# A change to a kernel

A Trainium2 kernel in raw Bass. Each change is traced through the code before it is run; then its result is given, and at the end why.

## The inputs

From the reference program:

~~~python
kernel_name = 'mk_flamingo_gated_d1_seqx_r4_a84ed0'
~~~

The reference program's inputs, by name, type and shape:

~~~text
x: float32 [1, 2048, 256]
ctx_768: float32 [1, 1601, 192]
g_xattn: float32 [1]
g_ffn: float32 [1]
L0_xattn_Wq: float32 [256, 256]
L0_xattn_bq: float32 [256]
L0_xattn_Wk: float32 [192, 256]
L0_xattn_bk: float32 [256]
L0_xattn_Wv: float32 [192, 256]
L0_xattn_bv: float32 [256]
L0_xattn_W1: float32 [256, 512]
L0_xattn_b1: float32 [512]
L0_xattn_W2: float32 [512, 256]
L0_xattn_b2: float32 [256]
L0_ffn_Wg: float32 [256, 16]
L0_ffn_bg: float32 [16]
L0_ffn_w1: float32 [16, 256, 256]
L0_ffn_b1: float32 [16, 1]
L0_ffn_w2: float32 [16, 256, 256]
L0_ffn_b2: float32 [16, 1]
L0_ffn_w3: float32 [16, 256, 256]
L0_ffn_b3: float32 [16, 1]
~~~

## The kernel

This version passes the check below. Parts that the changes do not touch are left out, as marked.

~~~python
import concourse.bass as bass
from concourse import mybir
from contextlib import ExitStack
F32, BF16, U32, I32 = mybir.dt.float32, mybir.dt.bfloat16, mybir.dt.uint32, mybir.dt.int32
ALU, ACT, AX = mybir.AluOpType, mybir.ActivationFunctionType, mybir.AxisListType
T, D, C, S = 2048, 256, 192, 1601
H, DH = 16, 16
FF = 2 * D
EX, TOP = 16, 64
EPS = 1e-5
SCALE = 1.0 / DH ** 0.5
QB = 512
NB = T // QB
HG = 4
NG = H // HG
STEPS = NB * NG
# ... lines 17 to 23 stand in the diff
ACH = QT * QCHUNKS
LEAD = 1
# ... lines 26 to 31 stand in the diff
DVE_SPLITS = 5
STORES = {"k": 1, "q": 3}
# ... lines 34 to 43 left out
    return sorted(units, key=lambda u: u[0])
def spare_bank_order():
    order = [("neg", 0)]
    for n in range(STEPS):
        order += [("neg", n + 1) if u == "neg" else (u, n // NG - 1) for _, u in plan(n)]
    order += [(u, NB - 1) for _, u in MLP_UNITS + LN_UNITS]
# ... lines 50 to 55 stand in the diff
    def after(self, k):
        return Step(self.n0 + k, self.r)
    def count(self, per_step, plus=0):
        const = per_step * self.n0 + plus
        return const if self.r is None else self.r * (per_step * NG) + const
    def use(self, unit):
        k = ORDER[(unit, self.n0 if unit == "neg" else self.n0 // NG)]
        return k if self.r is None else self.r * USES_PER_BLOCK + k
    def block(self, plus=0, scale=1):
        const = (self.n0 // NG + plus) * scale
        return const if self.r is None else self.r * scale + const
    def halves(self, scale):
        const = self.n0 // 2 * scale
        return const if self.r is None else self.r * (NG // 2 * scale) + const
def wait(eng, sem, value):
    if not isinstance(value, int) or value > 0:
        eng.wait_ge(sem, value)
# ... lines 73 to 80 left out
def row_max_chunks(n0):
    out = []
    for q in range(QT):
        ahead, t = 1 + (q + LEAD) // QT, (q + LEAD) % QT
# ... lines 85 to 91 stand in the diff
            return es.enter_context(nc.sbuf_tensor(name, shape, dt))
        def pb(name, shape, dt):
            return es.enter_context(nc.psum_tensor(name, shape, dt))
        def sem(name):
            return es.enter_context(nc.semaphore(name))
# ... lines 97 to 111 stand in the diff
        xn_tv = xn_t[:, :].rearrange("p (k n) -> p k n", k=2)
        hidden = xn_t[:, 0:4 * QB].rearrange("p (m n) -> p m n", m=4)
        att_t = xn_t[:, 4 * QB:6 * QB].rearrange("p (k n) -> p k n", k=2)
        xn2_t = xn_t[:, 6 * QB:8 * QB].rearrange("p (k n) -> p k n", k=2)
        ctx_sb = sb("ctx_sb", [128, 2, S], F32)
        logits = ctx_sb[0:EX, :, :].rearrange("p k s -> p (k s)")[:, 0:T]
        wq_sb = sb("wq_sb", [128, 2, D], F32)
        wk_sb = sb("wk_sb", [CH, 2, D], F32)
        wv_sb = sb("wv_sb", [CH + 1, 2, D], F32)
        bqk = sb("bqk", [128, 2, 2], F32)
        w1_sb = sb("w1_sb", [128, 2, FF], F32)
        b1_sb = sb("b1_sb", [128, 4], F32)
        w2_sb = sb("w2_sb", [128, 4, D], F32)
        b2_sb = sb("b2_sb", [128, D], F32)
        wg_sb = sb("wg_sb", [128, 2, EX], F32)
        bg_sb = sb("bg_sb", [EX, 1], F32)
        eb_sb = sb("eb_sb", [128, 3, EX // 2], F32)
        gate_in = sb("gate_in", [128, 2], F32)
        gate = sb("gate", [128, 2], F32)
        eps = sb("eps", [128, 1], F32)
        ident = sb("ident", [128, 128], F32)
        spread = sb("spread", [128, 2, 128], F32)
# ... lines 134 to 142 left out
        rden = sb("rden", [128, QB], F32)
        pv_raw = sb("pv_raw", [128, 2, QB], F32)
        cmax = sb("cmax", [128, 2, HG * QT * 4], F32)
# ... lines 146 to 152 left out
        SPLIT = ([split_bufs(p_flat[:, i * 2 * QB * 2:(i * 2 + 2) * 2 * QB]) for i in range(2)],
                 [split_bufs(split_g[:, i, :]) for i in range(2)])
        q_scr = [dram(f"q_scr{m}", [6, 128, T], BF16) for m in range(2)]
        k_scr = [dram(f"k_scr{m}", [3, 128, S], BF16) for m in range(2)]
        xn2_scr = dram("xn2_scr", [T, D], F32)
        logit_scr = dram("logit_scr", [EX, T], F32)
        cand_scr = dram("cand_scr", [128, TOP], F32)
        cand_id_scr = dram("cand_id_scr", [128 * TOP, 1], U32)
# ... lines 161 to 185 stand in the diff
        neg_split, neg_rows = sem("neg_split"), sem("neg_rows")
        scores_ready, exp_done, pv_done, pv_out = (
            sem("scores_ready"), sem("exp_done"), sem("pv_done"), sem("pv_out"))
        att_moved, rden_ready = [sem(f"att_moved{i}") for i in range(2)], sem("rden_ready")
        x2_stored, xn2_stored, logit_stored = sem("x2_stored"), sem("xn2_stored"), sem("logit_stored")
# ... lines 191 to 209 left out
        h_out = xn_t[:, 8 * D:16 * D].rearrange("p (a n) -> p a n", a=EX // 2)
        y_out = x_in[:, EX // 2:EX, :]
        w_in = [sem(f"w_in{l}") for l in range(3)]
# ... lines 213 to 221 left out
        x_gathered = [sem(f"x_gathered{a}") for a in range(EX // 2)]
        t_filled, t_free, l_filled, l_free = sem("t_filled"), sem("t_free"), sem("l_filled"), sem("l_free")
        scattered = sem("scattered")
        chunk_off = small[:, 0:1]
        exp_off = small[0:EX, 1:2]
        neg_top = small[0:EX, 2:3]
# ... lines 228 to 264 stand in the diff
                else:
                    for j, (lo, hi) in enumerate(((0, 3), (3, 5), (5, 6))):
# ... lines 267 to 288 stand in the diff
                if s.g == 0 and s.n0 >= NG:
                    wait(sp, spare_free, Step(s.n0 - NG, s.r).use("bc1") + 1)
# ... lines 291 to 296 left out
            def store_x2(b):
                wait(sp, spare_free, b.use("w2_3") + 1)
                sp.dma_start(out[bass.ds(b.block(scale=QB), QB), :].rearrange("(t p) d -> p t d", p=128),
                             x2[:, :, :]).then_inc(x2_stored, 16)
            def store_xn2(b):
                wait(sp, ln_out, b.block(1, QT) + NB * QT)
                sp.dma_start(xn2_scr[bass.ds(b.block(scale=QB), QB), :].rearrange("(t p) d -> p t d", p=128),
                             xn2[:, :, :]).then_inc(xn2_stored, 16)
            def store_logits(b):
                wait(sp, spare_free, b.use("lg") + 1)
                sp.dma_start(logit_scr[:, bass.ds(b.block(scale=QB), QB)],
                             logits[:, bass.ds(b.block(scale=QB), QB)]).then_inc(logit_stored, 16)
# ... lines 309 to 327 stand in the diff
                prev = Step(s.n0 - NG, s.r)
# ... lines 329 to 335 stand in the diff
                    store_logits(prev)
                if s.n0 + 1 < STEPS:
                    put_neg(s.after(1))
# ... lines 339 to 354 stand in the diff
            sp.wait_ge(cand_ready, 25)
            sp.dma_start(cand_scr, cand[:, :]).then_inc(cand_stored, 16)
# ... lines 357 to 373 left out
            sp.wait_ge(token_stored, 16)
            sp.dma_start(token_exp[:, :], token_scr.rearrange("a (h j) -> j (a h)", h=2), allow_slow_non_contiguous=True
# ... lines 376 to 399 stand in the diff
                full, rest, parts = SPLIT[1][i % 2]
# ... lines 401 to 409 stand in the diff
                split(c)
            pool.wait_ge(b2_scaled, 1)
# ... lines 412 to 432 left out
            for e in range(EX):
# ... lines 434 to 439 left out
                pool.indirect_dma_start(out, bass.IndirectOffsetOnAxis(token_exp[:, e:e + 1], 0),
                                        y_out[r0:r0 + TOP, a, :], None, compute_op=ALU.add,
                                        bounds_check=T - 1).then_inc(scattered, 16)
# ... lines 443 to 450 stand in the diff
                tiles = slice(b * QT, (b + 1) * QT)
                act.activation(std[:, tiles], moments[:, tiles, 1], ACT.Sqrt, bias=eps[:, :]).then_inc(ln_std, 1)
            def transposed_x(b):
                for k in range(2):
                    act.wait_ge(xt_filled, 2 * b + k + 1)
                    act.activation(xn_tv[:, k, b * QB:(b + 1) * QB], (ps_m if k == 0 else ps_v)[:, :],
                                   ACT.Copy).then_inc(xt_free, 1)
            def projected(c):
                kind, m, c0, n = PROJ[c]
                eng, i = SPLITS_OF(c)
                full, _, parts = SPLIT[eng][i % 2]
# ... lines 462 to 487 stand in the diff
                elif what == "xt":
# ... lines 489 to 497 stand in the diff
                    act.activation(hidden[:, m, :], ps_m[:, :], ACT.Relu,
                                   bias=b1_sb[:, m:m + 1]).then_inc(spare_free, 1)
                elif name.startswith("tr"):
                    wait(act, spare_filled, b.use(name) + 1)
                    act.activation(xn2_t[:, int(name[2]), :], ps_m[:, :], ACT.Copy).then_inc(spare_free, 1)
# ... lines 503 to 509 left out
            def pv_copy(s):
# ... lines 511 to 513 left out
                act.activation(pv_raw[:, s.g % 2, :], ps_v[:, :], ACT.Copy).then_inc(pv_out, 1)
            def step(s):
                units = dict()
                for kt, name in plan(s.n0):
# ... lines 518 to 530 stand in the diff
                    if kt == 1 and s.n0 > NG and s.g == 1:
                        router_std(Step(s.n0 - NG, s.r))
# ... lines 533 to 548 left out
            act.activation(weight[:, :], top_v[:, :], ACT.Exp, bias=neg_top).then_inc(top_exp, 1)
            for g in range(2):
                for l in range(2):
                    for a4 in range(HALF):
# ... lines 553 to 559 stand in the diff
                    act.wait_ge(l_free, q + 1)
        @block.vector
        def _(dve):
            dve.memset(eps[:, :], EPS).then_inc(eps_ready, 1)
# ... lines 564 to 578 left out
            def split(c):
                kind, m, c0, n = PROJ[c]
                full, rest, parts = SPLIT[0][c % 2]
                dve.wait_ge(part1_ready, c + 1)
                dve.tensor_tensor(out=rest[:, 0:n], in0=full[:, 0:n], in1=parts[:, 0, 0:n],
                                  op=ALU.subtract).then_inc(split_v, 1)
                dve.wait_ge(split_v, 3 * c + 1)
                dve.tensor_copy(parts[:, 1, 0:n], rest[:, 0:n]).then_inc(split_v, 1)
                dve.wait_ge(split_v, 3 * c + 2)
                dve.tensor_tensor(out=parts[:, 2, 0:n], in0=rest[:, 0:n], in1=parts[:, 1, 0:n],
                                  op=ALU.subtract).then_inc(split_v, 1)
            def x_moments(b):
                dve.wait_ge(x_loaded[b], 16)
                moments_of(x_in[:, b * QT:(b + 1) * QT, :], QT * b, QT * b)
            def x_normal(b):
                if b:
# ... lines 595 to 617 stand in the diff
                if s.n0 >= 2:
                    wait(dve, spare_filled, Step(s.n0 - 2, s.r).use("neg") + 1)
# ... lines 620 to 622 left out
            def neg_to_parts(s):
# ... lines 624 to 628 left out
                dve.tensor_tensor(out=neg_rest[:, :], in0=ps_m[0:HG * QT, 0:128], in1=neg_parts[:, 0, :],
                                  op=ALU.subtract).then_inc(spare_free, 1)
                wait(dve, spare_free, s.use("neg") + 1)
                dve.tensor_copy(neg_parts[:, 1, :], neg_rest[:, :]).then_inc(neg_split, 1)
                wait(dve, neg_split, s.count(3, 2))
                dve.tensor_tensor(out=neg_parts[:, 2, :], in0=neg_rest[:, :], in1=neg_parts[:, 1, :],
# ... lines 635 to 640 stand in the diff
                    k = int(name[2])
                    wait(dve, spare_filled, b.use(name) + 1)
                    dve.tensor_tensor(out=att_t[:, k, :], in0=ps_m[:, :], in1=att_raw[:, k, :],
                                      op=ALU.mult).then_inc(spare_free, 1)
# ... lines 645 to 693 left out
            for what, i in PROLOGUE_DVE:
                if what == "xt":
                    x_normal(i)
                else:
                    q, h = i
                    for c in range(4):
                        row_max(Step(q // QT), q % QT, h, c)
# ... lines 701 to 706 stand in the diff
            for _, name in MLP_UNITS:
# ... lines 708 to 752 left out
            for g in range(2):
# ... lines 754 to 762 left out
                for a4 in range(HALF):
                    a = g * HALF + a4
                    q = (g * 3 + 2) * HALF + a4
# ... lines 766 to 785 stand in the diff
                pe.wait_ge(ln_out, QT * (b + 1))
                for k in range(2):
                    if b:
                        pe.wait_ge(xt_free, 2 * b + k - 1)
                    for t in range(QT):
                        last = pe.transpose((ps_m if k == 0 else ps_v)[:, t * 128:(t + 1) * 128],
                                            xn2[:, t, k * 128:(k + 1) * 128], ident[:, :])
# ... lines 793 to 818 stand in the diff
                    wait(pe, spare_free, s.use("neg"))
                else:
                    pe.wait_ge(xt_free, 2 * NB)
# ... lines 822 to 830 stand in the diff
                    last = pe.matmul(ps_m[:, :], spread[:, int(name[2]), :], rden[:, :], start=True, stop=True)
                elif name.startswith("w1_"):
                    m = int(name[3])
                    for k in range(2):
                        last = pe.matmul(ps_m[:, :], w1_sb[:, k, m * 128:(m + 1) * 128], att_t[:, k, :],
# ... lines 836 to 841 left out
                elif name.startswith("tr"):
                    k = int(name[2])
                    wait(pe, ln_out, b.block(1, QT) + NB * QT)
                    for t in range(QT):
                        last = pe.transpose(ps_m[:, t * 128:(t + 1) * 128], xn2[:, t, k * 128:(k + 1) * 128],
                                            ident[:, :])
                elif name == "lg":
                    for k in range(2):
                        last = pe.matmul(ps_m[0:EX, :], wg_sb[:, k, :], xn2_t[:, k, :], start=k == 0, stop=k == 1)
# ... lines 851 to 863 stand in the diff
                todo = iter(chunks)
# ... lines 865 to 867 left out
                        break
# ... lines 869 to 883 stand in the diff
                    elif s.n0:
                        times_v(s.after(-1), KT - 1)
                    for at, name in plan(s.n0):
                        if at == kt:
# ... lines 888 to 894 stand in the diff
                        pe.wait_ge(q_in, 16)
                    project(i)
                elif what == "xt":
# ... lines 898 to 905 stand in the diff
                    for c in range(4):
# ... lines 907 to 915 stand in the diff
            for _, name in MLP_UNITS + LN_UNITS:
                unit(past, name)
            pe.wait_ge(spare_free, len(ORDER))
            for g in range(2):
                for l in range(3):
                    for a4 in range(HALF):
# ... lines 922 to 931 left out
                        for k in range(2):
                            last = pe.transpose(ps_t[a4][:, k * 128:(k + 1) * 128],
                                                src[:, k * 128:(k + 1) * 128], ident[:, :])
                        last.then_inc(t_filled, 1)
                    for a4 in range(HALF):
# ... lines 937 to 949 stand in the diff
def prologue_order():
    order = [("proj", c) for c in range(4)] + [("xt", 0), ("proj", 4)] + [("proj", c) for c in range(5, 9)]
    rest = [("proj", 9), ("xt", 1), ("proj", 10), ("proj", 11), ("xt", 2), ("proj", 12), ("proj", 13),
# ... lines 953 to 960 left out
    order = [u for u in PROLOGUE if u[0] == "max" or u[0] == "xt" and u[1]]
    for b in range(1, NB):
        at = order.index(("xt", b))
# ... lines 964 to 966 left out
PROLOGUE_DVE = prologue_order_dve()
# ... lines 968 to 973 stand in the diff
    def d_major(a):
        a = np.asarray(a)
# ... lines 976 to 982 stand in the diff
        "bqk": np.stack([rows(d_major(L0_xattn_bq), 2), rows(d_major(L0_xattn_bk), 2)], axis=1),
# ... lines 984 to 1000 left out
    nc = bacc.Bacc("TRN2", target_bir_lowering=False, num_devices=1)
# ... lines 1002 to 1008 stand in the diff
    return result.results[0]["out"]
~~~

## The check

Each version is built for the chip and then run in the instruction-level simulator with its race detector on. The run must end, and the outputs must be finite and agree with the reference within bounds. A version can fail by a data race, a semaphore race, a deadlock, NaN or inf, wrong values, a read of memory that it has not written, or a refusal by the build. The simulator fills memory that was never written with NaN and refuses most reads of bytes that still belong to an earlier tile.

## Change 1, to the kernel above

~~~diff
--- before.py
+++ after.py
@@ -17,7 +17,8 @@
 QT = QB // 128
 KT = -(-S // 128)
 KLAST = S - (KT - 1) * 128
-PAIRS = 2 * KT
+TILES = HG * KT
+RING = 3
 KC = -(-S // 4)
 CHUNKS = [(c * KC, min(KC, S - c * KC)) for c in range(4)]
 QCHUNKS = HG * 4
@@ -26,6 +27,10 @@
 PARTS = 3 * DH * 2
 HM = 8
 CH = C // 2
+K_WORDS, Q_WORDS, V_WORDS = HG * S // 2, HG * QB // 2, KT * HG * (DH + 1)
+GROUP_WORDS = K_WORDS + Q_WORDS + V_WORDS
+EXPERT_WORDS = 2 * D
+FIT = [0, 0, 2 * GROUP_WORDS // EXPERT_WORDS, 3 * GROUP_WORDS // EXPERT_WORDS, 3 * EX]
 PROJ = ([("k", 0, c, n) for c, n in CHUNKS] + [("q", 0, 0, QB)] + [("k", 1, c, n) for c, n in CHUNKS]
         + [("q", 1, 0, QB)] + [("q", m, b * QB, QB) for b in range(1, NB) for m in (0, 1)])
 NPROJ = len(PROJ)
@@ -50,6 +55,13 @@
     return {key: k for k, key in enumerate(order)}
 ORDER = spare_bank_order()
 USES_PER_BLOCK = NG + len(MLP_UNITS) + len(LN_UNITS)
+def expert_dmas(layer):
+    cuts = sorted({4 * k for k in range(3 * EX // 4)} | {f for f in FIT if f < 3 * EX})
+    return sum(layer * EX <= c < (layer + 1) * EX for c in cuts)
+def ring_wait(j, per_step):
+    if j >= RING:
+        return j - RING + 1
+    return max(k for k in range(per_step) if k % RING == j) + 1 - per_step
 class Step:
     def __init__(self, n0, r=None):
         self.n0, self.r, self.g = n0, r, n0 % NG
@@ -85,7 +97,7 @@
         if n0 + ahead < STEPS:
             out += [(ahead, t, h, c) for h in range(HG) for c in range(4)]
     return out
-def flamingo(nc, x, ctx_t, wq, b_qk, wk, wv, bv, w1, b1, w2, b2, wg, bg, gates, ew, eb, out):
+def flamingo(nc, ident_c, spread_c, ones_c, ones_row, x, ctx_t, wq, b_qk, wk, wv, bv, w1, b1, w2, b2, wg, bg, gates, ew, eb, out):
     es = ExitStack()
     with es:
         def sb(name, shape, dt):
@@ -97,15 +109,16 @@
         def dram(name, shape, dt):
             return nc.dram_tensor(name, shape, dt, kind="Internal").ap()
         region = sb("region", [128, 3 * EX * 2 * D], F32)
-        used = [0]
-        def carve(words):
-            used[0] += words
-            return region[:, used[0] - words:used[0]]
-        k_rows = carve(H * S // 2).bitcast(BF16).rearrange("p (h s) -> p h s", h=H)
-        q_rows = carve(H * QB // 2).bitcast(BF16).rearrange("p (g h n) -> p g h n", g=NG, h=HG)
-        v_cols = carve(KT * H * (DH + 1)).rearrange("p (k h d) -> p k h d", k=KT, h=H)
-        p_flat = carve(4 * 2 * QB)
-        probs = p_flat.rearrange("p (s b n) -> p s b n", s=4, b=2)
+        k_rows, q_rows, v_cols = [], [], []
+        for g in range(NG):
+            at = g * GROUP_WORDS
+            k_rows.append(region[:, at:at + K_WORDS].bitcast(BF16).rearrange("p (h s) -> p h s", h=HG))
+            at += K_WORDS
+            q_rows.append(region[:, at:at + Q_WORDS].bitcast(BF16).rearrange("p (h n) -> p h n", h=HG))
+            at += Q_WORDS
+            v_cols.append(region[:, at:at + V_WORDS].rearrange("p (k h d) -> p k h d", k=KT, h=HG))
+        p_flat = region[:, NG * GROUP_WORDS:NG * GROUP_WORDS + 2 * HG * QB]
+        probs = p_flat.rearrange("p (s h n) -> p s h n", s=2, h=HG)
         w_exp = region[:, :].rearrange("p (l e k o) -> p l e k o", l=3, e=EX, k=2)
         x_in = sb("x_in", [128, T // 128, D], F32)
         xn_t = sb("xn_t", [128, 2 * T], F32)
@@ -161,25 +174,24 @@
         place_scr = dram("place_scr", [EX, TOP], U32)
         weight_scr = dram("weight_scr", [EX, TOP], F32)
         token_scr = dram("token_scr", [EX // 2, 128], U32)
-        ps_s = pb("ps_s", [128, 4, 512], F32)
-        ps_a = pb("ps_a", [128, 2, 512], F32)
+        ps_s = pb("ps_s", [128, RING, 512], F32)
+        ps_a = pb("ps_a", [128, RING, 512], F32)
         ps_v = pb("ps_v", [128, 512], F32)
         ps_m = pb("ps_m", [128, 512], F32)
         ctx_in, x_loaded, q_in, v_in, mlp_in = sem("ctx_in"), [sem(f"x_loaded{b}") for b in range(NB)], \
             sem("q_in"), sem("v_in"), sem("mlp_in")
-        v_bias_rows = sem("v_bias_rows")
         gates_in, gates_ready = sem("gates_in"), sem("gates_ready")
-        eps_ready, ident_zero, ident_ready, spread_zero, spread_ready = (
-            sem("eps_ready"), sem("ident_zero"), sem("ident_ready"), sem("spread_zero"), sem("spread_ready"))
-        ones_rows, v_ones, rden_zero = sem("ones_rows"), sem("v_ones"), sem("rden_zero")
+        eps_ready, ident_in, ones_in, v_ones, rden_zero = (
+            sem("eps_ready"), sem("ident_in"), sem("ones_in"), sem("v_ones"), sem("rden_zero"))
         b2_scaled, x_biased = sem("b2_scaled"), sem("x_biased")
         ln_stat, ln_mean, ln_std, ln_rstd, ln_out = (
             sem("ln_stat"), sem("ln_mean"), sem("ln_std"), sem("ln_rstd"), sem("ln_out"))
         xt_filled, xt_free = sem("xt_filled"), sem("xt_free")
         proj_filled, proj_free, part1_ready = sem("proj_filled"), sem("proj_free"), sem("part1_ready")
+        part2_ready = sem("part2_ready")
         split_v, split_g_s = sem("split_v"), sem("split_g_s")
         stored = [sem(f"stored{c}") for c in range(NPROJ)]
-        k_relaid = [sem(f"k_relaid{m}") for m in range(2)]
+        k_relaid = [sem(f"k_relaid{g}") for g in range(NG)]
         q_loaded = [sem(f"q_loaded{g}") for g in range(NG)]
         a_filled, a_free, neg_ready = sem("a_filled"), sem("a_free"), sem("neg_ready")
         spare_filled, spare_free = sem("spare_filled"), sem("spare_free")
@@ -228,37 +240,54 @@
         exp_sum = small[0:EX, 3:4]
         exp_rsum = small[0:EX, 4:5]
         ps_t = [ps_a[:, 0, :], ps_a[:, 1, :], ps_v[:, :], ps_m[:, :]]
+        ps_l = [ps_s[:, 0, :], ps_s[:, 1, :], ps_s[:, 2, :], ps_a[:, 2, :]]
+        tail_banks = [ps_m[:, :], ps_a[:, 0, :], ps_a[:, 1, :], ps_a[:, 2, :]]
         HALF = EX // 4
         block = es.enter_context(nc.Block())
         SPLITS_OF = lambda c: (0, c) if c < DVE_SPLITS else (1, c - DVE_SPLITS)
         NEG_DMAS, ATT_DMAS = 3 * 16, (HG + 1) * 16
+        def bank(s, name):
+            return ps_m[:, :] if s.n0 < STEPS else tail_banks[int(name[-1]) if name != "lg" else 0]
+        def first_of(name):
+            return name[:-1] + "0" if name != "lg" else name
         @block.sync
         def _(sp):
             for k in range(2):
                 sp.dma_start(ctx_sb[0:CH, k, :], ctx_t[k * CH:(k + 1) * CH, :]).then_inc(ctx_in, 16)
-            sp.dma_start(wk_sb[:, :, :], wk.rearrange("(k p) o -> p k o", k=2)).then_inc(ctx_in, 16)
-            sp.dma_start(bqk[:, :, :], b_qk).then_inc(ctx_in, 16)
-            for b in range(NB):
+                if k == 0:
+                    sp.dma_start(wk_sb[:, :, :], wk.rearrange("(k p) o -> p k o", k=2)).then_inc(ctx_in, 16)
+            def load_x(b):
                 sp.dma_start(x_in[:, b * QT:(b + 1) * QT, :],
                              x[b * QB:(b + 1) * QB, :].rearrange("(t p) d -> p t d", p=128)
                              ).then_inc(x_loaded[b], 16)
-                if b == 0:
-                    sp.dma_start(wq_sb[:, :, :], wq.rearrange("(k p) o -> p k o", k=2)).then_inc(q_in, 16)
-                    sp.dma_start(gate_in[:, :], gates).then_inc(gates_in, 16)
-            sp.dma_start(wv_sb[0:CH, :, :], wv.rearrange("(k p) o -> p k o", k=2)).then_inc(v_in, 16)
-            sp.dma_start(wv_sb[CH:CH + 1, 1, :], bv).then_inc(v_in, 16)
-            sp.dma_start(b2_sb[:, :], b2).then_inc(mlp_in, 16)
-            sp.dma_start(w1_sb[:, :, :], w1.rearrange("(k p) o -> p k o", k=2)).then_inc(mlp_in, 16)
-            sp.dma_start(b1_sb[:, :], b1).then_inc(mlp_in, 16)
-            sp.dma_start(w2_sb[:, :, :], w2.rearrange("(k p) o -> p k o", k=4)).then_inc(mlp_in, 16)
-            sp.dma_start(wg_sb[:, :, :], wg.rearrange("(k p) o -> p k o", k=2)).then_inc(mlp_in, 16)
-            sp.dma_start(bg_sb[:, :], bg).then_inc(mlp_in, 16)
-            sp.dma_start(eb_sb[:, :, :], eb).then_inc(mlp_in, 16)
+            load_x(0)
+            sp.dma_start(ident[:, :], ident_c).then_inc(ident_in, 16)
+            sp.dma_start(gate_in[:, :], gates).then_inc(gates_in, 16)
+            sp.dma_start(bqk[:, :, :], b_qk).then_inc(ctx_in, 16)
+            sp.dma_start(wq_sb[:, :, :], wq.rearrange("(k p) o -> p k o", k=2)).then_inc(q_in, 16)
+            load_x(1)
+            def load_later():
+                load_x(2)
+                load_x(3)
+                for g in range(NG):
+                    sp.dma_start(k_rows[g][PARTS:PARTS + 3, :, :].rearrange("p h s -> p (h s)"), ones_c
+                                 ).then_inc(ones_in, 16)
+                sp.dma_start(wv_sb[0:CH, :, :], wv.rearrange("(k p) o -> p k o", k=2)).then_inc(v_in, 16)
+                sp.dma_start(wv_sb[CH:CH + 1, 1, :], bv).then_inc(v_in, 16)
+                sp.dma_start(ctx_sb[CH:CH + 1, 1, :], ones_row).then_inc(v_in, 16)
+                sp.dma_start(spread[:, :, :], spread_c).then_inc(mlp_in, 16)
+                sp.dma_start(b2_sb[:, :], b2).then_inc(mlp_in, 16)
+                sp.dma_start(w1_sb[:, :, :], w1.rearrange("(k p) o -> p k o", k=2)).then_inc(mlp_in, 16)
+                sp.dma_start(b1_sb[:, :], b1).then_inc(mlp_in, 16)
+                sp.dma_start(w2_sb[:, :, :], w2.rearrange("(k p) o -> p k o", k=4)).then_inc(mlp_in, 16)
+                sp.dma_start(wg_sb[:, :, :], wg.rearrange("(k p) o -> p k o", k=2)).then_inc(mlp_in, 16)
+                sp.dma_start(bg_sb[:, :], bg).then_inc(mlp_in, 16)
+                sp.dma_start(eb_sb[:, :, :], eb).then_inc(mlp_in, 16)
             def store(c):
                 kind, m, c0, n = PROJ[c]
                 eng, i = SPLITS_OF(c)
                 parts = SPLIT[eng][i % 2][2]
-                sp.wait_ge((split_v, split_g_s)[eng], 3 * (i + 1))
+                sp.wait_ge((split_v, split_g_s)[eng], (3, 2)[eng] * (i + 1))
                 if kind == "k":
                     sp.dma_start(k_scr[m][:, :, c0:c0 + n].rearrange("j p n -> p j n"),
                                  parts[:, :, 0:n]).then_inc(stored[c], 16)
@@ -267,22 +296,24 @@
                         sp.dma_start(q_scr[m][lo:hi, :, c0:c0 + n].rearrange("j p n -> p j n"),
                                      parts[:, j:j + 1, 0:n].broadcast_to([128, hi - lo, n])
                                      ).then_inc(stored[c], 16)
-            def relay_k(c):
-                _, m, c0, n = PROJ[c]
-                sp.wait_ge(stored[c], 16)
-                for row, parts in ((0, 3), (3, 2), (5, 1)):
-                    sp.dma_start(k_rows[row * DH:(row + parts) * DH, m * HM:(m + 1) * HM, c0:c0 + n],
-                                 k_scr[m][0:parts, :, c0:c0 + n].rearrange("j (d h) n -> (j d) h n", h=HM)
-                                 ).then_inc(k_relaid[m], 16)
+            def relay_k(m):
+                for c in range(NPROJ):
+                    if PROJ[c][:2] == ("k", m):
+                        sp.wait_ge(stored[c], 16)
+                for g in range(2):
+                    for row, parts in ((0, 3), (3, 2), (5, 1)):
+                        src = k_scr[m][0:parts, :, :].rearrange("j (d h) n -> (j d) h n", h=HM)
+                        sp.dma_start(k_rows[2 * m + g][row * DH:(row + parts) * DH, :, :],
+                                     src[:, g * HG:(g + 1) * HG, :]).then_inc(k_relaid[2 * m + g], 16)
             def load_q(s):
                 m, h0 = s.g * HG // HM, s.g * HG % HM
-                sp.dma_start(q_rows[0:PARTS, s.g, :, :],
+                sp.dma_start(q_rows[s.g][0:PARTS, :, :],
                              q_scr[m].rearrange("j (d h) n -> (j d) h n", h=HM)
                              [:, h0:h0 + HG, bass.ds(s.block(scale=QB), QB)]).then_inc(q_loaded[s.g], 16)
             def put_neg(s):
                 sp.wait_ge(neg_split, s.count(3, 3))
                 for j in range(3):
-                    sp.dma_start(q_rows[PARTS + j:PARTS + j + 1, s.g, :, :].rearrange("p h n -> p (h n)"),
+                    sp.dma_start(q_rows[s.g][PARTS + j:PARTS + j + 1, :, :].rearrange("p h n -> p (h n)"),
                                  neg_parts[:, j, :]).then_inc(neg_rows, 16)
             def move_attention(s):
                 wait(sp, pv_out, s.count(1, 1))
@@ -309,19 +340,32 @@
             first_second_half = next(c for c in range(NPROJ) if PROJ[c][:2] == ("q", 1))
             for c in range(first_second_half + 1):
                 store(c)
-                if c and PROJ[c - 1][0] == "k":
-                    relay_k(c - 1)
-                if PROJ[c][0] == "q":
+                if PROJ[c + 1][0] == "q":
+                    relay_k(PROJ[c][1])
+                if c == 4:
                     sp.wait_ge(stored[c], 48)
-                    if PROJ[c][1] == 0:
-                        load_q(Step(0))
-                        load_q(Step(1))
+                    load_q(Step(0))
+                    load_q(Step(1))
+                    load_later()
+            sp.wait_ge(stored[first_second_half], 48)
             for c in range(first_second_half + 1, NPROJ):
                 store(c)
             put_neg(Step(0))
+            def load_experts(groups, upto):
+                for u in range(FIT[groups], FIT[upto]):
+                    l, e = u // EX, u % EX
+                    if u == FIT[groups] or e == 0 or e % 4 == 0:
+                        n = min(4 - e % 4, FIT[upto] - u)
+                        sp.dma_start(w_exp[:, l, e:e + n, :, :].rearrange("p e k o -> p (e k) o"),
+                                     ew[l][e:e + n, :, :].rearrange("e (k p) o -> p (e k) o", k=2)
+                                     ).then_inc(w_in[l], 16)
             def step(s):
                 if s.n0 >= 1:
                     move_attention(s.after(-1))
+                if s.n0 == STEPS - 2:
+                    load_experts(0, 2)
+                if s.n0 == STEPS - 1:
+                    load_experts(2, 3)
                 if s.n0 == 1:
                     for c in range(first_second_half + 1, NPROJ):
                         sp.wait_ge(stored[c], 48)
@@ -329,7 +373,7 @@
                 if s.n0 > NG and s.g == 1:
                     store_x2(prev)
                 if s.n0 + 2 < STEPS:
-                    wait(sp, scores_ready, s.count(PAIRS, -PAIRS))
+                    wait(sp, scores_ready, s.count(TILES, -TILES))
                     load_q(s.after(2))
                 if s.n0 > NG and s.g == 1:
                     store_xn2(prev)
@@ -339,16 +383,10 @@
             run_steps(sp, step)
             last = Step(STEPS - 1)
             move_attention(last)
-            sp.wait_ge(pv_done, KT * STEPS)
-            for l in range(3):
-                for k in range(2):
-                    sp.dma_start(w_exp[:, l, :, k, :],
-                                 ew[l][:, k * 128:(k + 1) * 128, :].rearrange("e p o -> p e o")
-                                 ).then_inc(w_in[l], 16)
-                if l == 0:
-                    store_x2(last)
-                    store_xn2(last)
-                    store_logits(last)
+            load_experts(3, 4)
+            store_x2(last)
+            store_xn2(last)
+            store_logits(last)
             sp.wait_ge(logit_stored, 16 * NB)
             sp.dma_start(chunk_logits[:, :], logit_scr.rearrange("e (c n) -> (e c) n", c=8)
                          ).then_inc(chunk_in, 16)
@@ -376,24 +414,6 @@
                          ).then_inc(token_exp_in, 16)
         @block.gpsimd
         def _(pool):
-            pool.memset(ident[:, :], 0.0).then_inc(ident_zero, 1)
-            pool.wait_ge(ident_zero, 1)
-            pool.affine_select(out=ident[:, :], in_=ident[:, :], compare_op=ALU.not_equal, fill=1.0, base=0,
-                               pattern=[[-1, 128]], channel_multiplier=1).then_inc(ident_ready, 1)
-            pool.wait_ge(ident_ready, 1)
-            pool.memset(k_rows[PARTS:PARTS + 3, :, :], 1.0).then_inc(ones_rows, 1)
-            pool.wait_ge(ones_rows, 1)
-            pool.memset(ctx_sb[CH:CH + 1, 1, :], 1.0).then_inc(v_bias_rows, 1)
-            pool.wait_ge(v_bias_rows, 1)
-            pool.memset(v_cols[:, :, :, :], 1.0).then_inc(v_ones, 1)
-            pool.memset(spread[:, :, :], 0.0).then_inc(spread_zero, 1)
-            pool.wait_ge(spread_zero, 1)
-            pool.affine_select(out=spread[:, :, :].rearrange("p k (h d) -> p k h d", d=DH),
-                               in_=spread[:, :, :].rearrange("p k (h d) -> p k h d", d=DH),
-                               compare_op=ALU.not_equal, fill=1.0, base=0,
-                               pattern=[[-HM, 2], [-1, HM], [0, DH]], channel_multiplier=1
-                               ).then_inc(spread_ready, 1)
-            pool.memset(rden[:, :], 0.0).then_inc(rden_zero, 1)
             def split(c):
                 kind, m, c0, n = PROJ[c]
                 i = c - DVE_SPLITS
@@ -401,9 +421,7 @@
                 pool.wait_ge(part1_ready, c + 1)
                 pool.tensor_tensor(out=rest[:, 0:n], in0=full[:, 0:n], in1=parts[:, 0, 0:n],
                                    op=ALU.subtract).then_inc(split_g_s, 1)
-                pool.wait_ge(split_g_s, 3 * i + 1)
-                pool.tensor_copy(parts[:, 1, 0:n], rest[:, 0:n]).then_inc(split_g_s, 1)
-                pool.wait_ge(split_g_s, 3 * i + 2)
+                pool.wait_ge(part2_ready, i + 1)
                 pool.tensor_tensor(out=parts[:, 2, 0:n], in0=rest[:, 0:n], in1=parts[:, 1, 0:n],
                                    op=ALU.subtract).then_inc(split_g_s, 1)
             for c in range(DVE_SPLITS, NPROJ):
@@ -443,8 +461,6 @@
             pool.wait_ge(scattered, 16 * EX)
         @block.scalar
         def _(act):
-            act.wait_ge(gates_in, 16)
-            act.activation(gate[:, :], gate_in[:, :], ACT.Tanh).then_inc(gates_ready, 1)
             act.wait_ge(eps_ready, 1)
             def block_std(b):
                 act.wait_ge(ln_mean, QT * (b + 1))
@@ -462,26 +478,41 @@
                 act.wait_ge(proj_filled, c + 1)
                 if i >= 2:
                     act.wait_ge(stored[c - 2], 16 * STORES[PROJ[c - 2][0]])
-                act.activation(full[:, 0:n], ps_s[:, c % 4, 0:n], ACT.Identity,
+                act.activation(full[:, 0:n], ps_s[:, c % RING, 0:n], ACT.Identity,
                                bias=bqk[:, 0 if kind == "q" else 1, m:m + 1]).then_inc(proj_free, 1)
                 act.wait_ge(proj_free, c + 1)
                 act.activation(parts[:, 0, 0:n], full[:, 0:n], ACT.Copy).then_inc(part1_ready, 1)
+                if c > DVE_SPLITS:
+                    second_part(c - 1)
+            def second_part(c):
+                i, n = c - DVE_SPLITS, PROJ[c][3]
+                _, rest, parts = SPLIT[1][i % 2]
+                act.wait_ge(split_g_s, 2 * i + 1)
+                act.activation(parts[:, 1, 0:n], rest[:, 0:n], ACT.Copy).then_inc(part2_ready, 1)
             def values(v):
                 keys = 128 if v < KT - 1 else KLAST
                 act.wait_ge(proj_filled, NPROJ + v + 1)
                 if v == 0:
-                    act.wait_ge(v_ones, 1)
-                act.activation(v_cols[0:keys, v, :, 0:DH],
-                               ps_s[0:keys, (NPROJ + v) % 4, 0:D].rearrange("p (h d) -> p h d", h=H),
-                               ACT.Copy).then_inc(proj_free, 1)
+                    act.wait_ge(v_ones, NG)
+                for g in range(NG):
+                    cols = slice(g * HG * DH, (g + 1) * HG * DH)
+                    last = act.activation(v_cols[g][0:keys, v, :, 0:DH],
+                                          ps_s[0:keys, (NPROJ + v) % RING, cols].rearrange("p (h d) -> p h d", h=HG),
+                                          ACT.Copy)
+                last.then_inc(proj_free, 1)
+            act.wait_ge(gates_in, 16)
+            act.activation(gate[:, :], gate_in[:, :], ACT.Tanh).then_inc(gates_ready, 1)
             act.wait_ge(ctx_in, 64)
-            for c in range(4):
+            projected(0)
+            block_std(0)
+            for c in range(1, 4):
                 projected(c)
-            block_std(0)
             transposed_x(0)
             for what, i in PROLOGUE[5:]:
                 if what == "proj":
                     projected(i)
+                    if i == NPROJ - 1:
+                        second_part(i)
                     if i == 8:
                         for b in range(1, NB):
                             block_std(b)
@@ -489,9 +520,10 @@
                     transposed_x(i)
                 elif what == "v":
                     values(i)
-            act.wait_ge(mlp_in, 16 * 7)
+            act.wait_ge(mlp_in, 16 * 8)
             def unit(s, name):
                 b = Step(s.n0 - NG, s.r)
+                ps_m = bank(s, name)
                 if name.startswith("w1_"):
                     m = int(name[3])
                     wait(act, spare_filled, b.use(name) + 1)
@@ -518,13 +550,12 @@
                     units.setdefault(kt, []).append(name)
                 for kt in range(KT):
                     keys = 128 if kt < KT - 1 else KLAST
-                    for hp in range(2):
-                        j = 2 * kt + hp
-                        wait(act, scores_ready, s.count(PAIRS, j + 1))
-                        if hp == 0 and s.n0 * KT + kt >= 2:
+                    for h in range(HG):
+                        j = HG * kt + h
+                        wait(act, scores_ready, s.count(TILES, j + 1))
+                        if h == 0 and s.n0 * KT + kt >= 2:
                             wait(act, pv_done, s.count(KT, kt - 1))
-                        slot = (s.g * PAIRS + j) % 4
-                        act.activation(probs[0:keys, slot, :, :], ps_s[0:keys, 2 * hp:2 * hp + 2, :], ACT.Exp,
+                        act.activation(probs[0:keys, (s.g * KT + kt) % 2, h, :], ps_s[0:keys, j % RING, :], ACT.Exp,
                                        scale=SCALE).then_inc(exp_done, 1)
                     if kt == 0 and s.n0 >= 1:
                         pv_copy(s.after(-1))
@@ -553,7 +584,7 @@
                         a = g * HALF + a4
                         q = (g * 3 + l) * HALF + a4
                         act.wait_ge(l_filled, q + 1)
-                        act.activation(h_out[:, a, :], ps_s[:, a4, 0:D], ACT.Relu,
+                        act.activation(h_out[:, a, :], ps_l[a4][:, 0:D], ACT.Relu,
                                        bias=eb_sb[:, l, a:a + 1]).then_inc(l_free, 1)
                 for a4 in range(HALF):
                     q = (g * 3 + 2) * HALF + a4
@@ -595,23 +626,23 @@
                     dve.wait_ge(xt_filled, 2 * b)
                 dve.wait_ge(ln_mean, QT * (b + 1))
                 normalise(x_in[:, b * QT:(b + 1) * QT, :], b, QT * b)
-            for c in range(4):
+            dve.memset(rden[:, :], 0.0).then_inc(rden_zero, 1)
+            for g in range(NG):
+                dve.memset(v_cols[g][:, :, :, DH:DH + 1], 1.0).then_inc(v_ones, 1)
+            x_moments(0)
+            split(0)
+            x_normal(0)
+            for c in range(1, 5):
                 split(c)
-            x_moments(0)
-            x_normal(0)
-            split(4)
             for b in range(1, NB):
                 x_moments(b)
-            dve.wait_ge(mlp_in, 16 * 7)
-            dve.wait_ge(gates_ready, 1)
-            dve.tensor_scalar(b2_sb[:, :], b2_sb[:, :], gate[:, 0:1], None, ALU.mult).then_inc(b2_scaled, 1)
             def row_max(s, t, h, c):
                 g_local = (t * HG + h) * 4 + c
                 if g_local == 0 and s.n0 >= 2:
                     wait(dve, neg_ready, s.count(1, -1))
                 wait(dve, a_filled, s.count(ACH, g_local + 1))
                 col = (h * QT + t) * 4 + c
-                dve.reduce_max(cmax[:, s.g % 2, col:col + 1], ps_a[:, g_local % 2, 0:CHUNKS[c][1]],
+                dve.reduce_max(cmax[:, s.g % 2, col:col + 1], ps_a[:, g_local % RING, 0:CHUNKS[c][1]],
                                AX.X).then_inc(a_free, 1)
             def neg_max(s):
                 wait(dve, a_free, s.count(ACH, ACH))
@@ -635,6 +666,7 @@
                                   op=ALU.subtract).then_inc(neg_split, 1)
             def unit(s, name):
                 b = Step(s.n0 - NG, s.r)
+                ps_m = bank(s, name)
                 if name == "neg":
                     neg_to_parts(s.after(1))
                 elif name.startswith("bc"):
@@ -701,6 +733,9 @@
                     if i == (QT - 1, HG - 1):
                         neg_max(Step(0))
             neg_to_parts(Step(0))
+            dve.wait_ge(mlp_in, 16 * 8)
+            dve.wait_ge(gates_ready, 1)
+            dve.tensor_scalar(b2_sb[:, :], b2_sb[:, :], gate[:, 0:1], None, ALU.mult).then_inc(b2_scaled, 1)
             run_steps(dve, step)
             last, past = Step(STEPS - 1), Step(STEPS)
             denominators(last)
@@ -766,20 +801,20 @@
                     dve.wait_ge(l_filled, q + 1)
                     if q == 2 * HALF:
                         dve.wait_ge(weight_in, 16)
-                    dve.tensor_scalar(y_out[:, a, :], ps_s[:, a4, 0:D], eb_sb[:, 2, a:a + 1],
+                    dve.tensor_scalar(y_out[:, a, :], ps_l[a4][:, 0:D], eb_sb[:, 2, a:a + 1],
                                       weight_slot[:, a:a + 1], ALU.add, ALU.mult).then_inc(l_free, 1)
         @block.tensor
         def _(pe):
             def project(c):
                 kind, m, c0, n = PROJ[c]
-                if c >= 4:
-                    pe.wait_ge(proj_free, c - 3)
+                if c >= RING:
+                    pe.wait_ge(proj_free, c - RING + 1)
                 w, src = (wk_sb, ctx_sb) if kind == "k" else (wq_sb, xn_tv)
                 rows = CH if kind == "k" else 128
                 if kind == "q":
                     pe.wait_ge(xt_free, 2 * (c0 // QB) + 2)
                 for k in range(2):
-                    last = pe.matmul(ps_s[:, c % 4, 0:n], w[0:rows, k, m * 128:(m + 1) * 128],
+                    last = pe.matmul(ps_s[:, c % RING, 0:n], w[0:rows, k, m * 128:(m + 1) * 128],
                                      src[0:rows, k, c0:c0 + n], start=k == 0, stop=k == 1)
                 last.then_inc(proj_filled, 1)
             def transpose_x(b):
@@ -793,26 +828,23 @@
                     last.then_inc(xt_filled, 1)
             def values(v):
                 keys = 128 if v < KT - 1 else KLAST
-                pe.wait_ge(proj_free, NPROJ + v - 3)
+                pe.wait_ge(proj_free, NPROJ + v - RING + 1)
                 for k in range(2):
                     rows = CH + k
-                    last = pe.matmul(ps_s[0:keys, (NPROJ + v) % 4, 0:D], ctx_sb[0:rows, k, v * 128:v * 128 + keys],
+                    last = pe.matmul(ps_s[0:keys, (NPROJ + v) % RING, 0:D], ctx_sb[0:rows, k, v * 128:v * 128 + keys],
                                      wv_sb[0:rows, k, :], start=k == 0, stop=k == 1)
                 last.then_inc(proj_filled, 1)
             def row_max(s, t, h, c):
                 g_local = (t * HG + h) * 4 + c
                 if g_local == 0:
                     wait(pe, q_loaded[s.g], s.block(1, 16))
-                    if s.n0 == 0:
-                        pe.wait_ge(k_relaid[0], 12 * 16)
-                    if s.n0 == HM // HG:
-                        pe.wait_ge(k_relaid[1], 12 * 16)
-                if s.n0 or g_local >= 2:
-                    wait(pe, a_free, s.count(ACH, g_local - 1))
+                    if s.n0 < NG:
+                        pe.wait_ge(k_relaid[s.n0], 3 * 16)
+                if s.n0 or g_local >= RING:
+                    wait(pe, a_free, s.count(ACH, ring_wait(g_local, ACH)))
                 c0, n = CHUNKS[c]
-                head = s.g * HG + h
-                pe.matmul(ps_a[:, g_local % 2, 0:n], q_rows[0:PARTS, s.g, h, t * 128:(t + 1) * 128],
-                          k_rows[0:PARTS, head, c0:c0 + n], start=True, stop=True).then_inc(a_filled, 1)
+                pe.matmul(ps_a[:, g_local % RING, 0:n], q_rows[s.g][0:PARTS, h, t * 128:(t + 1) * 128],
+                          k_rows[s.g][0:PARTS, h, c0:c0 + n], start=True, stop=True).then_inc(a_filled, 1)
             def transpose_neg(s):
                 wait(pe, neg_ready, s.count(1, 1))
                 if s.n0:
@@ -822,9 +854,10 @@
                 pe.transpose(ps_m[0:HG * QT, 0:128], negmax[:, s.g % 2, :], ident[:, :]).then_inc(spare_filled, 1)
             def unit(s, name):
                 b = Step(s.n0 - NG, s.r)
+                ps_m = bank(s, name)
                 if name == "neg":
                     return transpose_neg(s.after(1))
-                wait(pe, spare_free, b.use(name))
+                wait(pe, spare_free, b.use(name if s.n0 < STEPS else first_of(name)))
                 if name.startswith("bc"):
                     if name == "bc0":
                         wait(pe, rden_ready, b.block(1))
@@ -851,13 +884,12 @@
                 last.then_inc(spare_filled, 1)
             def times_v(s, kt):
                 keys = 128 if kt < KT - 1 else KLAST
-                wait(pe, exp_done, s.count(PAIRS, 2 * kt + 2))
+                wait(pe, exp_done, s.count(TILES, HG * (kt + 1)))
                 if kt == 0 and s.n0:
                     wait(pe, pv_out, s.count(1))
                 for h in range(HG):
-                    slot = (s.g * PAIRS + 2 * kt + h // 2) % 4
-                    last = pe.matmul(ps_v[32 * h:32 * h + DH + 1, :], v_cols[0:keys, kt, s.g * HG + h, :],
-                                     probs[0:keys, slot, h % 2, :], start=kt == 0, stop=kt == KT - 1)
+                    last = pe.matmul(ps_v[32 * h:32 * h + DH + 1, :], v_cols[s.g][0:keys, kt, h, :],
+                                     probs[0:keys, (s.g * KT + kt) % 2, h, :], start=kt == 0, stop=kt == KT - 1)
                 last.then_inc(pv_done, 1)
             def step(s):
                 chunks = row_max_chunks(s.n0)
@@ -869,15 +901,13 @@
                 for kt in range(KT):
                     keys = 128 if kt < KT - 1 else KLAST
                     for h in range(HG):
-                        j = 2 * kt + h // 2
-                        if h % 2 == 0 and s.n0 * PAIRS + j >= 2:
-                            wait(pe, exp_done, s.count(PAIRS, j - 1))
+                        j = HG * kt + h
+                        if s.n0 * TILES + j >= RING:
+                            wait(pe, exp_done, s.count(TILES, ring_wait(j, TILES)))
                         if kt == 0 and h == 0:
                             wait(pe, neg_rows, s.count(NEG_DMAS, NEG_DMAS))
-                        mm = pe.matmul(ps_s[0:keys, h, :], k_rows[0:PARTS + 3, s.g * HG + h, kt * 128:kt * 128 + keys],
-                                       q_rows[0:PARTS + 3, s.g, h, :], start=True, stop=True)
-                        if h % 2:
-                            mm.then_inc(scores_ready, 1)
+                        pe.matmul(ps_s[0:keys, j % RING, :], k_rows[s.g][0:PARTS + 3, h, kt * 128:kt * 128 + keys],
+                                  q_rows[s.g][0:PARTS + 3, h, :], start=True, stop=True).then_inc(scores_ready, 1)
                         next_chunk()
                     if kt:
                         times_v(s, kt - 1)
@@ -888,7 +918,7 @@
                             unit(s, name)
                     next_chunk()
             pe.wait_ge(ctx_in, 64)
-            pe.wait_ge(ident_ready, 1)
+            pe.wait_ge(ident_in, 16)
             for what, i in PROLOGUE:
                 if what == "proj":
                     if PROJ[i][0] == "q":
@@ -898,8 +928,7 @@
                     transpose_x(i)
                 elif what == "v":
                     if i == 0:
-                        pe.wait_ge(v_in, 32)
-                        pe.wait_ge(v_bias_rows, 1)
+                        pe.wait_ge(v_in, 48)
                     values(i)
                 else:
                     q, h = i
@@ -907,9 +936,8 @@
                         row_max(Step(q // QT), q % QT, h, c)
             transpose_neg(Step(0))
             pe.wait_ge(proj_free, NPROJ + KT)
-            pe.wait_ge(ones_rows, 1)
-            pe.wait_ge(mlp_in, 16 * 7)
-            pe.wait_ge(spread_ready, 1)
+            pe.wait_ge(ones_in, 16 * NG)
+            pe.wait_ge(mlp_in, 16 * 8)
             run_steps(pe, step)
             last, past = Step(STEPS - 1), Step(STEPS)
             times_v(last, KT - 1)
@@ -937,13 +965,13 @@
                         a = g * HALF + a4
                         q = (g * 3 + l) * HALF + a4
                         if a4 == 0 and g == 0:
-                            pe.wait_ge(w_in[l], 32)
+                            pe.wait_ge(w_in[l], 16 * expert_dmas(l))
                         pe.wait_ge(t_free, q + 1)
                         if q >= HALF:
                             pe.wait_ge(l_free, q - HALF + 1)
                         for k in range(2):
                             for e2 in range(2):
-                                last = pe.matmul(ps_s[e2 * TOP:(e2 + 1) * TOP, a4, 0:D],
+                                last = pe.matmul(ps_l[a4][e2 * TOP:(e2 + 1) * TOP, 0:D],
                                                  h_in[:, a, k, e2 * TOP:(e2 + 1) * TOP],
                                                  w_exp[:, l, 2 * a + e2, k, :], start=k == 0, stop=k == 1)
                         last.then_inc(l_filled, 1)
@@ -968,6 +996,7 @@
 def kernel(x, ctx_768, g_xattn, g_ffn, L0_xattn_Wq, L0_xattn_bq, L0_xattn_Wk, L0_xattn_bk, L0_xattn_Wv,
            L0_xattn_bv, L0_xattn_W1, L0_xattn_b1, L0_xattn_W2, L0_xattn_b2, L0_ffn_Wg, L0_ffn_bg, L0_ffn_w1,
            L0_ffn_b1, L0_ffn_w2, L0_ffn_b2, L0_ffn_w3, L0_ffn_b3):
+    import ml_dtypes
     import numpy as np
     import concourse.bacc as bacc
     from concourse.bass_utils import run_bass_kernel_spmd
@@ -976,7 +1005,12 @@
         return a.reshape(-1, 2, HM, DH).transpose(0, 1, 3, 2).reshape(-1, D)
     def rows(a, k):
         return np.asarray(a).reshape(k, 128).T
+    head_of_row = np.arange(D).reshape(2, 128) // DH
     arrays = {
+        "ident": np.eye(128, dtype=np.float32),
+        "spread": (np.arange(128)[:, None, None] == head_of_row).astype(np.float32),
+        "ones": np.ones((3, HG * S), ml_dtypes.bfloat16),
+        "ones_row": np.ones((1, S), np.float32),
         "x": np.asarray(x)[0],
         "ctx_t": np.asarray(ctx_768)[0].T,
         "wq": d_major(L0_xattn_Wq),
@@ -1002,7 +1036,7 @@
     ap = {k: nc.dram_tensor("in_" + k, v.shape, mybir.dt.from_np(v.dtype), kind="ExternalInput").ap()
           for k, v in arrays.items()}
     out = nc.dram_tensor("out", (1, T, D), F32, kind="ExternalOutput").ap()
-    flamingo(nc, ap["x"], ap["ctx_t"], ap["wq"], ap["bqk"], ap["wk"], ap["wv"], ap["bv"], ap["w1"], ap["b1"],
+    flamingo(nc, ap["ident"], ap["spread"], ap["ones"], ap["ones_row"], ap["x"], ap["ctx_t"], ap["wq"], ap["bqk"], ap["wk"], ap["wv"], ap["bv"], ap["w1"], ap["b1"],
              ap["w2"], ap["b2"], ap["wg"], ap["bg"], ap["gates"], (ap["ew1"], ap["ew2"], ap["ew3"]), ap["eb"],
              out.rearrange("o t d -> (o t) d"))
     result = run_bass_kernel_spmd(nc, [{"in_" + k: v for k, v in arrays.items()}], core_ids=[0])
~~~

### Trace

1. The diff, in order:
- Constants: TILES 52, RING 3, group word counts, FIT.
- New helpers `expert_dmas`, `ring_wait`.
- `flamingo` gains four inputs; `region` is carved per head group.
- PSUM: `ps_s` and `ps_a` have three banks each. Semaphores: `part2_ready` is new, `k_relaid` is per group, constant semaphores change.
- Sync: load order, `load_later`, `store` count, `relay_k(m)`, `load_q`, `put_neg`, `load_experts`.
- Pool: constant building removed, split shortened. Scalar: `second_part`, per-group `values`, per-head exp.
- Vector: memsets, prologue order, ring slots. Tensor: ring waits, tail banks, `ps_l`, `w_in` counts.
- Host: constant arrays.

2. Space. K_WORDS = 4·1601/2 = 3202, Q_WORDS = 1024, V_WORDS = 13·4·17 = 884, so a group is 5110 words. Four groups are 20440 and probs 4096, total 24536, inside region's 3·16·512 = 24576. `SPLIT` slices `p_flat` at 0:2048 and 2048:4096, which fits. PSUM: 3+3+1+1 = 8 banks, the Trainium skill's count per partition.

3. Does the score ring reuse a bank too early? For j=3 the wait is 1, so tile 0 has been read. For j=0 of a later step the last k with k%3=0 is 51, giving 52−52 = 0, so exp_done ≥ 52·n0. For j=1 it is 49, giving −2, that is tile 49 of the step before. j=51 waits 49, tile 48. For ps_a with 64 chunks, j=0 maps to 63. Each wait names the last user of its bank.

4. Probs: slot (g·13+kt)%2; 52 per block is even, so parity carries across blocks. Exp at kt waits pv_done for kt−1 groups of the step, that is the reader of kt−2. PE waits HG·(kt+1) exps. Sound.

5. Removed pool constants. `ident` comes by DMA with `ident_in` 16 awaited by PE. `spread` joins `mlp_in`: spread, b2, w1, b1, w2, wg, bg, eb are eight, and all waits say 16·8. `ctx_in`: two ctx halves, wk, bqk make 64. `v_in`: wv, bv, ones_row make 48, as awaited. `ones_in` 16·NG covers the four rows blocks. `v_cols` has only column DH set to one, by four DVE memsets; `values` waits `v_ones` NG and fills columns 0:DH for the keys that `times_v` reads. The unwritten partitions of the last kt are outside `keys`.

6. Pool split with the ACT part. Does the chain close? `projected(7)` has i=2 and waits stored[5]; that needs part2 of c=5, done inside `projected(6)`. Store waits 2·(i+1) on `split_g_s`. For the last projection `second_part(i)` is called explicitly. The DVE prologue does split(0) then x_normal(0), which needs block_std(0), issued on ACT after projected(0). No cycle.

7. Experts. FIT = [0,0,19,29,48]. Words for u<19 end at 9728 ≤ 10220, groups 0 and 1; issued at step 14 after `move_attention` of step 13, whose `pv_out` count 14 follows the PE reads. Units 19..28 end at 14848 ≤ 15330, groups 1 and 2, issued after step 14's pv_out. The rest follows step 15's. DMAs: layer 0 four; layer 1 at u=16, 19, 20, 24, 28, 29, six; layer 2 four. `expert_dmas(1)` counts cuts 16,19,20,24,28,29, also six.

8. Tail banks. `first_of` makes w1_m wait only for the use before w1_0, with m picking a distinct bank of four; w2_0 waits for all four w1 readers. Closed by `b.use(... first_of(name))`.

9. Relay of k. PROJ by index: 0–3 are ("k",0), 4 is ("q",0,0), 5–8 are ("k",1), 9 is ("q",1,0), 10 is ("q",0,512), from `for b in range(1, NB) for m in (0, 1)`. So `first_second_half` = 9 and the loop runs c = 0..9. The test is `if PROJ[c + 1][0] == "q": relay_k(PROJ[c][1])`. Trips: c=0..2, next is k, no relay. c=3, next is 4, q: relay_k(0). c=4, next is 5, k: none. c=5..7 none. c=8, next is 9, q: relay_k(1). c=9, next is PROJ[10], which is q: relay_k(PROJ[9][1]) = relay_k(1) once more.

10. Is that second call harmless? The body waits stored[5..8], already met, then issues six DMAs to `k_rows[2]` and `k_rows[3]` rows 0:96, the same bytes as the six from c=8. Between them SP executes only `store(9)`, which waits `split_g_s`; nothing waits on `k_relaid[2]` or `[3]`. The Trainium skill states on DMA that two DMAs through the same engine are not ordered in their writes, and that only the full completion count orders them. So the writes overlap with no order.

11. Readers. PE does `pe.wait_ge(k_relaid[s.n0], 3 * 16)` for groups 2 and 3. The semaphore now reaches 96. 48 is reachable when the first three DMAs land, or by a mixture of partial counts from both sets. The bytes rewritten are equal, so values would agree; the ordering does not. In the old loop `relay_k` ran only where `PROJ[c - 1][0] == "k"`, once per chunk.

12. Weighing. Every other place traced closes. The duplicate relay occurs on every schedule. Its first consequence in time is the write-over-write on `k_rows[2]` at c=9, in the prologue, before PE reaches the group 2 wait in the main steps. A semaphore race on `k_relaid[2]`, if any, comes only with the later wait. The forecast is a data race, with a semaphore race as the alternative.

Verdict before the run: it fails with a data race (chance of passing: 7 in 100).

### Result

The version failed with a data race.

~~~text
RaceCondition: Single-core race (core 0)
WRITE(region) without proper synchronization with prior op WRITE(region) that updates k_relaid2 to 16, but this WRITE only waited on k_relaid2 >= 0. Both are SDMA packets (numbered per (queue, engine) ring, over the whole run, in the order their producers registered them): prior is packets on HWDGE queue of SP (qSPDynamicHW) engines 0,1,2,3,4,5,6,7,8,9,10,11,12,13,14,15 (#45 on engine 0); current is packets on HWDGE queue of SP (qSPDynamicHW) engines 0,1,2,3,4,5,6,7,8,9,10,11,12,13,14,15 (#54 on engine 0): same ring (engine 0), but no packet from #45 up to (not including) #54 carries DMB or WB [cut]
Prior Instruction I-115 :  SP DMACopy wait:S[stored8]>=16 out=[dt.bfloat16@region_set+20440:[[49152, 48], [1, 6404]]] in=[dt.bfloat16@k_scr1_set:[[12808, 48], [1, 6404]]] queue=qSPDynamicHW mode=Copy oob_is_err=True cce_op=AluOpType.bypass single_packet=False ant_dge_precooked=True  update:S[k_relaid2]+=16
Current Instruction I-129 :  SP DMACopy wait:S[stored8]>=16 out=[dt.bfloat16@region_set+20440:[[49152, 48], [1, 6404]]] in=[dt.bfloat16@k_scr1_set:[[12808, 48], [1, 6404]]] queue=qSPDynamicHW mode=Copy oob_is_err=True cce_op=AluOpType.bypass single_packet=False ant_dge_precooked=True  update:S[k_relaid2]+=16
~~~

## Trying a fix

Steps 9 to 11 found this fault: relay_k(1) runs at c=8 and again at c=9, as PROJ[10] is a q. I-115 and I-129 are the same copy into k_rows[2], both updating k_relaid2, unordered. The repair must require PROJ[c] to be a k, restoring one relay per half.

~~~diff
--- before.py
+++ after.py
@@ -341,5 +341,5 @@
             for c in range(first_second_half + 1):
                 store(c)
-                if PROJ[c + 1][0] == "q":
+                if PROJ[c][0] == "k" and PROJ[c + 1][0] == "q":
                     relay_k(PROJ[c][1])
                 if c == 4:
~~~

The relay now runs only at c=3 and c=8, so each of the four k_relaid semaphores gets three increments of 16, exactly the 48 that PE awaits, and no region row is written twice. No space or bank changes. The run had stopped in the prologue, so a later fault could still show: the expert loads over earlier groups, the tail banks with their semaphore counts, or the split between Pool and ACT. Chance of passing: 72 in 100.

The patched version passed the check.

The run confirms that relaying only at c=3 and c=8 passes the check; the patched version was not run on a chip. The patch cures the fault and gives up nothing. "restoring one relay per half" is false: the old loop relayed once per k chunk, awaited at `12 * 16`. "no region row is written twice" holds only for the relays: `load_q` and `load_experts` rewrite parts of `region`.

## Why change 1 failed

The rule that decides the case is in the message and in the Trainium skill's DMA page: sharing a queue does not order two writes; a wait on the first DMA's full completion count does. Before the change, `if c and PROJ[c - 1][0] == "k":` kept q projections out of the relay.

On a chip the two writes carry equal bytes. Six DMAs then feed a semaphore awaited at `3 * 16`, and that page says increments shared by DMAs in flight can meet a wait before the data has landed; here PE first waits on `q_loaded[s.g]`, raised by a DMA that SP issues after both relays.

The trace in hindsight. The forecast was right. Steps 9 and 10 decided it, and both hold: the trips through c=9, then the two unordered relays of half 1. The result settles step 10's question whether equal bytes on one queue are harmless to the checker: they are not. Step 11's `3 * 16`, now fed by six DMAs, is the same extra call seen from the reader; the message does not report it, and the patched version lacks it. Steps 3 to 8 found no fault, in agreement with the patched version, which passed.

To carry over. When a change alters the test that guards a DMA call in a loop, run the loop to its last trip and count the calls per buffer. A second DMA into the same bytes must be ordered after the first, for example by a wait of the issuing engine on the full completion count of the first or on work that itself waited for it.
